# A change to a kernel

A Trainium2 kernel in raw Bass. Each change is traced through the code before it is run; then its result is given, and at the end why.

## The inputs

From the reference program:

~~~python
kernel_name = 'mk_conv_seq_d1_conv_nchw256_07e6e9'
_drawn_inputs = setup_inputs
def setup_inputs(seed: int = 0):
    np.random.seed(seed)
    _w = jnp.asarray
    def _rec_inputs():
        import jax
        import jax.numpy as jnp
        _gk = jax.random.key(seed)
        x = -0.0002422 + 1 * jax.random.normal(jax.random.fold_in(_gk, 1), (64, 256, 64, 25), jnp.float32)
        return x
    x = _rec_inputs()
    def _L0_conv_setup():
        import jax, jax.numpy as jnp
        import numpy as np
        PSP_SIZES = (1, 4, 8, 16)
        def conv1x1(x, w, b):
            return jnp.einsum('bctv,oc->botv', x, w) + b[None, :, None, None]
        def psp(feats):
            n, c, t, v = feats.shape
            f = feats.reshape(n * v, c, t)
            outs = []
            for s in PSP_SIZES:
                p = f.reshape(n * v, c, s, t // s).mean(axis=-1)
                outs.append(p.reshape(n, c, s * v))
            return jnp.concatenate(outs, axis=-1)
        key = jax.random.key(seed)
        ks = jax.random.split(key, 8)
        B, C, T, V = (64, 256, 64, 25)
        C2 = C // 2
        std = 0.02
        return {'x': jax.random.normal(ks[0], (B, C, T, V), dtype=jnp.float32), 'g_w': jax.random.normal(ks[1], (C2, C), dtype=jnp.float32) * std, 'g_b': jnp.zeros((C2,), dtype=jnp.float32), 'theta_w': jax.random.normal(ks[2], (C2, C), dtype=jnp.float32) * std, 'theta_b': jnp.zeros((C2,), dtype=jnp.float32), 'W_w': jax.random.normal(ks[3], (C, C2), dtype=jnp.float32) * std, 'W_b': jnp.zeros((C,), dtype=jnp.float32), 'bn_gamma': jnp.ones((C,), dtype=jnp.float32), 'bn_beta': jnp.zeros((C,), dtype=jnp.float32), 'bn_mean': jnp.zeros((C,), dtype=jnp.float32), 'bn_var': jnp.ones((C,), dtype=jnp.float32)}
    _L0_conv_all = _L0_conv_setup()
    _L0_conv_in = {k: v for k, v in _L0_conv_all.items() if k in ('g_w', 'g_b', 'theta_w', 'theta_b', 'W_w', 'W_b', 'bn_gamma', 'bn_beta', 'bn_mean', 'bn_var', )}
    del _L0_conv_all
    return {
        "x": x,
        "L0_conv_g_w": _L0_conv_in["g_w"],
        "L0_conv_g_b": _L0_conv_in["g_b"],
        "L0_conv_theta_w": _L0_conv_in["theta_w"],
        "L0_conv_theta_b": _L0_conv_in["theta_b"],
        "L0_conv_W_w": _L0_conv_in["W_w"],
        "L0_conv_W_b": _L0_conv_in["W_b"],
        "L0_conv_bn_gamma": _L0_conv_in["bn_gamma"],
        "L0_conv_bn_beta": _L0_conv_in["bn_beta"],
        "L0_conv_bn_mean": _L0_conv_in["bn_mean"],
        "L0_conv_bn_var": _L0_conv_in["bn_var"],
    }
def setup_inputs(seed=0):
    import zlib
    import numpy as np
    out = dict(_drawn_inputs(seed))
    spreads = {'L0_conv_g_b': (0.0, 0.8),
     'L0_conv_theta_b': (0.0, 0.1),
     'L0_conv_W_b': (0.0, 0.1),
     'L0_conv_bn_gamma': (1.0, 0.2),
     'L0_conv_bn_beta': (0.0, 0.1),
     'L0_conv_bn_mean': (0.0, 0.1),
     'L0_conv_bn_var': (1.0, 0.2)}
    factors = {'L0_conv_g_w': 8.0, 'L0_conv_theta_w': 8.0, 'L0_conv_W_w': 8.0}
    for name, (base, spread) in spreads.items():
        noise = np.random.default_rng([zlib.crc32(name.encode()), seed]).standard_normal(out[name].shape)
        drawn = base * np.exp(spread * noise) if base else spread * noise
        out[name] = jnp.asarray(drawn.astype(out[name].dtype))
    for name, factor in factors.items():
        out[name] = (out[name] * factor).astype(out[name].dtype)
    return out
~~~

## The kernel

This version passes the check below. Lines that stand in the diff are not repeated here, as marked.

~~~python
from contextlib import ExitStack
import concourse.bass as bass
from concourse import mybir
F32 = mybir.dt.float32
F32R = mybir.dt.float32r
ALU = mybir.AluOpType
ACT = mybir.ActivationFunctionType
AX = mybir.AxisListType
P = 128
POOLS = (1, 4, 8, 16)
BN_EPS = 1e-5
XBUFS = 3
def psp_nonlocal_kernel(nc, x, g_wT, g_b, theta_wT, theta_b, W_wT, bn_params, out):
    B, C, T, V = x.shape
    C2 = g_wT.shape[1]
    N = T * V
    CH = C // P
    assert C == CH * P and C2 == P and CH == 2
    NC = 4
    CW = N // NC
    S = V * sum(POOLS)
# ... lines 22 to 29 stand in the diff
        at += V * s
    COARSE = level_at[POOLS[-1]][0]
    FINE = V * POOLS[-1]
    ctx = ExitStack()
    with ctx:
        def sb(name, shape, dt=F32):
            return ctx.enter_context(nc.sbuf_tensor(name, shape, dt))
        def sem(name):
            return ctx.enter_context(nc.semaphore(name))
        x_ring = sb("x_ring", [P, XBUFS * CH, N])
        pair_sums = sb("pair_sums", [P, CH, N // 2])
        sums32 = sb("sums32", [P, CH, N // 32])
        pooled = sb("pooled", [P, CH, S])
        phi_hi = sb("phi_hi", [P, 2, SP], F32R)
        phi_lo = sb("phi_lo", [P, 2, SP], F32R)
# ... lines 45 to 52 stand in the diff
        zinv = sb("zinv", [P, ST])
        y_sb = sb("y_sb", [P, N])
        ychunk_max = sb("ychunk_max", [P, NC])
# ... lines 56 to 62 stand in the diff
        Ww_sb = sb("Ww_sb", [P, C])
        Ww_scaled = sb("Ww_scaled", [P, C])
        gb_sb = sb("gb_sb", [P, 1])
        tb_sb = sb("tb_sb", [P, 1])
        bn = sb("bn", [P, 5, CH])
        bn_exp = sb("bn_exp", [P, CH])
        bn_inv = sb("bn_inv", [P, CH])
        bn_a = sb("bn_a", [P, CH])
        bn_c = sb("bn_c", [P, CH])
        ident = sb("ident", [P, P])
        ident_r = sb("ident_r", [P, P], F32R)
# ... lines 74 to 80 stand in the diff
        weights_landed = sem("weights_landed")
        ident_made = sem("ident_made")
        bn_step = sem("bn_step")
        consts_ready = sem("consts_ready")
        pads_cleared = sem("pads_cleared")
        pool_step = sem("pool_step")
        pooled_ready = sem("pooled_ready")
        g_ready = sem("g_ready")
        phi_hi_ready = sem("phi_hi_ready")
        phi_lo_ready = sem("phi_lo_ready")
        gT_ready = sem("gT_ready")
        gT_saved = sem("gT_saved")
        theta_ready = sem("theta_ready")
        theta_hi_ready = sem("theta_hi_ready")
        theta_lo_ready = sem("theta_lo_ready")
        f_ready = sem("f_ready")
        halves_ready = sem("halves_ready")
# ... lines 98 to 105 stand in the diff
        yzinv_ready = sem("yzinv_ready")
        W_scaled_ready = sem("W_scaled_ready")
        o_ready = sem("o_ready")
        res_added = sem("res_added")
        relu_done = sem("relu_done")
        stored = [sem("stored_lower"), sem("stored_upper")]
        x_dram = x.rearrange("b (h p) t v -> b p h (t v)", p=P)
        out_dram = out.rearrange("b (h p) t v -> b h p (t v)", p=P)
        def x_of(b):
            return x_ring[:, bass.ds((b % XBUFS) * CH, CH), :]
        def x_half(b, h):
            return x_ring[:, bass.ds((b % XBUFS) * CH + h, 1), :].rearrange("p o n -> p (o n)")
        def chunk(c, n=1):
# ... lines 119 to 150 stand in the diff
        def _(pool):
            nc.gpsimd.memset(ident[:], 0.0).then_inc(pool_step, 1)
            nc.gpsimd.memset(bn_exp[:], -0.5).then_inc(pool_step, 1)
            pool.wait_ge(pool_step, 2)
            nc.gpsimd.affine_select(out=ident[:], in_=ident[:], compare_op=ALU.not_equal, fill=1.0, base=0,
                                    pattern=[[-1, P]], channel_multiplier=1).then_inc(ident_made, 1)
            pool.wait_ge(bn_step, 1)
            nc.gpsimd.tensor_tensor(bn_inv[:], bn_inv[:], bn_exp[:], ALU.pow).then_inc(bn_step, 1)
            SETUP_STEPS = 2
            STEPS = 5
            def add_pairs(dst, src):
# ... lines 162 to 172 stand in the diff
                add_pairs(level(8), level(16)).then_inc(pool_step, 1)
                pool.wait_ge(pool_step, done + 3)
                add_pairs(level(4), level(8)).then_inc(pool_step, 1)
                pool.wait_ge(pool_step, done + 4)
# ... lines 177 to 187 stand in the diff
                pe.wait_ge(pooled_ready, b + 1)
                for s in reversed(POOLS):
                    lo, hi = level_at[s]
                    li = POOLS.index(s)
                    dst = pair_b[:, 0, 0:FINE] if s == POOLS[-1] else pair_b[:, 1, lo:hi]
                    for h in range(CH):
                        mm = nc.tensor.matmul(dst, gw_level[:, li, h, :], pooled[:, h, lo:hi],
                                              start=(h == 0), stop=(h == CH - 1))
                mm.then_inc(g_ready, 1)
            def transpose_phi(b, parity):
# ... lines 198 to 204 stand in the diff
            def make_theta(b, pair):
# ... lines 206 to 217 stand in the diff
                    dst = f_ps[0:SR, c, 0:CW]
                    hi, lo = phi_hi[:, parity, tile(t)], phi_lo[:, parity, tile(t)]
                    nc.tensor.matmul(dst, hi, theta_hi[:, chunk(c)], start=True, stop=False)
                    nc.tensor.matmul(dst, hi, theta_lo[:, chunk(c)], start=False, stop=False)
# ... lines 222 to 281 stand in the diff
            act.dma_start(tw_sb[:], theta_wT.rearrange("(h p) o -> p h o", p=P)).then_inc(weights_landed, 16)
            act.dma_start(Ww_sb[:], W_wT).then_inc(weights_landed, 16)
            act.dma_start(gb_sb[:], g_b.rearrange("(p o) -> p o", o=1)).then_inc(weights_landed, 16)
            act.dma_start(tb_sb[:], theta_b.rearrange("(p o) -> p o", o=1)).then_inc(weights_landed, 16)
            act.dma_start(bn[:], bn_params).then_inc(weights_landed, 16)
            act.wait_ge(weights_landed, 16 * WEIGHT_DMAS)
            for li, s in enumerate(POOLS):
                last = nc.scalar.mul(gw_level[:, li, :, :], gw_sb[:], float(s) / T)
            last.then_inc(consts_ready, 1)
            act.wait_ge(ident_made, 1)
            nc.scalar.copy(ident_r[:], ident[:]).then_inc(consts_ready, 1)
            def save_phi_hi(b, parity):
                act.wait_ge(g_ready, b + 1)
                nc.scalar.activation(phi_hi[:, parity, COARSE:S], pair_b[:, 0, 0:FINE], ACT.Identity,
                                     bias=gb_sb[:, 0:1])
                nc.scalar.activation(phi_hi[:, parity, 0:COARSE], pair_b[:, 1, 0:COARSE], ACT.Identity,
                                     bias=gb_sb[:, 0:1]).then_inc(phi_hi_ready, 1)
# ... lines 299 to 315 stand in the diff
                                     accum_out=yzsum[:, 0:1]).then_inc(yexp_ready, 1)
# ... lines 317 to 351 stand in the diff
        @block.vector
        def _(dve):
            if SP > S:
                nc.vector.memset(phi_hi[:, :, S:SP].bitcast(F32), 0.0).then_inc(pads_cleared, 1)
                nc.vector.memset(phi_lo[:, :, S:SP].bitcast(F32), 0.0).then_inc(pads_cleared, 1)
            dve.wait_ge(weights_landed, 16 * WEIGHT_DMAS)
            nc.vector.tensor_scalar(bn_inv[:], bn[:, 4, :], BN_EPS, None, ALU.add).then_inc(bn_step, 1)
            dve.wait_ge(bn_step, 2)
            nc.vector.tensor_tensor(bn_a[:], bn_inv[:], bn[:, 1, :], ALU.mult).then_inc(bn_step, 1)
            nc.vector.tensor_tensor(bn_c[:], bn[:, 0, :], bn[:, 3, :], ALU.subtract).then_inc(bn_step, 1)
            dve.wait_ge(bn_step, 4)
            nc.vector.tensor_tensor(bn_c[:], bn_c[:], bn_a[:], ALU.mult).then_inc(bn_step, 1)
            dve.wait_ge(bn_step, 5)
            nc.vector.tensor_tensor(bn_c[:], bn_c[:], bn[:, 2, :], ALU.add).then_inc(consts_ready, 1)
            def low_part(dst, psum, bias, hi):
                return nc.vector.scalar_tensor_tensor(out=dst, in0=psum, scalar=bias, in1=hi,
                                                      op0=ALU.add, op1=ALU.subtract)
            def save_phi_lo(b, parity):
                dve.wait_ge(phi_hi_ready, b + 1)
                low_part(phi_lo[:, parity, COARSE:S], pair_b[:, 0, 0:FINE], gb_sb[:, 0:1],
                         phi_hi[:, parity, COARSE:S].bitcast(F32))
                low_part(phi_lo[:, parity, 0:COARSE], pair_b[:, 1, 0:COARSE], gb_sb[:, 0:1],
                         phi_hi[:, parity, 0:COARSE].bitcast(F32)).then_inc(phi_lo_ready, 1)
# ... lines 375 to 381 stand in the diff
                for half in range(2):
                    dve.wait_ge(f_ready, 2 * (ST * b + t) + half + 1)
                    nc.vector.tensor_reduce(half_max[0:SR, half:half + 1],
                                            f_ps[0:SR, 2 * half:2 * half + 2, 0:CW], AX.XY, ALU.max,
                                            negate=True).then_inc(halves_ready, 1)
                dve.wait_ge(halves_ready, 2 * (ST * b + t + 1))
# ... lines 388 to 396 stand in the diff
                dve.wait_ge(y_saved, 4 * b + 4)
                nc.vector.tensor_reduce(yneg_max[:, 0:1], ychunk_max[:], AX.X, ALU.max,
                                        negate=True).then_inc(ymax_ready, 1)
            def scale_W(b):
                dve.wait_ge(yexp_ready, b + 1)
                nc.vector.reciprocal(yzinv[:, 0:1], yzsum[:, 0:1]).then_inc(yzinv_ready, 1)
# ... lines 403 to 428 stand in the diff
                    if with_last and t < NC:
# ... lines 430 to 450 stand in the diff
                phase(p + 1, 0)
            phase(LAST, LAST % 2, with_next=False)
            for c in range(NC):
                save_y(LAST, c)
            y_maximum(LAST)
            scale_W(LAST)
            for k in range(4):
                residual(LAST, k)
_BN_PARAMS = ("W_b", "bn_gamma", "bn_beta", "bn_mean", "bn_var")
def kernel(**inputs):
    import numpy as _np
    import concourse.bacc as _bacc
    from concourse import mybir as _mybir
    from concourse.bass_utils import run_bass_kernel_spmd as _run
    nc = _bacc.Bacc("TRN2", target_bir_lowering=False, num_devices=1)
    arrays = {"x": _np.ascontiguousarray(inputs["x"])}
    for name in ("g_w", "theta_w", "W_w"):
        arrays[name + "T"] = _np.ascontiguousarray(_np.asarray(inputs["L0_conv_" + name]).T)
    for name in ("g_b", "theta_b"):
        arrays[name] = _np.ascontiguousarray(inputs["L0_conv_" + name])
    stacked = _np.stack([_np.asarray(inputs["L0_conv_" + name]) for name in _BN_PARAMS])
    arrays["bn_params"] = _np.ascontiguousarray(stacked.reshape(len(_BN_PARAMS), -1, P).transpose(2, 0, 1))
    aps = {n: nc.dram_tensor("in_" + n, a.shape, _mybir.dt.from_np(a.dtype), kind="ExternalInput").ap()
           for n, a in arrays.items()}
    out = nc.dram_tensor("out", arrays["x"].shape, _mybir.dt.float32, kind="ExternalOutput").ap()
    psp_nonlocal_kernel(nc, aps["x"], aps["g_wT"], aps["g_b"], aps["theta_wT"], aps["theta_b"], aps["W_wT"],
                        aps["bn_params"], out)
    r = _run(nc, [{"in_" + n: a for n, a in arrays.items()}], core_ids=[0])
    return r.results[0]["out"]
~~~

## The check

Each version is built for the chip and then run in the instruction-level simulator with its race detector on. The run must end, and the outputs must be finite and agree with the reference within bounds. A version can fail by a data race, a semaphore race, a deadlock, NaN or inf, wrong values, a read of memory that it has not written, or a refusal by the build. The simulator fills memory that was never written with NaN and refuses most reads of bytes that still belong to an earlier tile.

## Change 1, to the kernel above

~~~diff
--- before.py
+++ after.py
@@ -22,8 +22,13 @@
     ST = -(-S // P)
     SR = -(-S // ST)
     SP = ST * SR
+    GT = 2
+    GC = ST // GT
+    GROUPS = NC * GC
+    SLOTS = 4
+    EARLY = 4
     BANK = 512
-    assert CW <= BANK and N == NC * CW
+    assert CW <= BANK and N == NC * CW and ST == GC * GT and GROUPS % SLOTS == 0
     level_at, at = {}, 0
     for s in POOLS:
         level_at[s] = (at, at + V * s)
@@ -45,8 +50,11 @@
         theta_hi = sb("theta_hi", [P, N], F32R)
         theta_lo = sb("theta_lo", [P, N], F32R)
         gT = sb("gT", [P, 2, ST * P])
-        gT_scaled = sb("gT_scaled", [P, ST * P])
+        gT_hi = sb("gT_hi", [P, ST * P], F32R)
+        gT_lo = sb("gT_lo", [P, ST * P], F32R)
         probs = sb("probs", [P, 2, ST, N])
+        probs_hi = sb("probs_hi", [P, SLOTS, GT, CW], F32R)
+        probs_lo = sb("probs_lo", [P, SLOTS, GT, CW], F32R)
         neg_max = sb("neg_max", [P, ST])
         half_max = sb("half_max", [P, 2])
         zsum = sb("zsum", [P, ST])
@@ -56,7 +64,6 @@
         yneg_max = sb("yneg_max", [P, 1])
         yzsum = sb("yzsum", [P, 1])
         yzinv = sb("yzinv", [P, 1])
-        o_sb = sb("o_sb", [P, CH, N])
         gw_sb = sb("gw_sb", [P, CH, C2])
         gw_level = sb("gw_level", [P, len(POOLS), CH, C2])
         tw_sb = sb("tw_sb", [P, CH, C2])
@@ -74,7 +81,9 @@
         f_ps = ctx.enter_context(nc.psum_tensor("f_ps", [P, NC, BANK], F32))
         pair_a = ctx.enter_context(nc.psum_tensor("pair_a", [P, 2, BANK], F32))
         pair_b = ctx.enter_context(nc.psum_tensor("pair_b", [P, 2, BANK], F32))
-        pairs = (pair_a, pair_b)
+        f_back = f_ps[:, 2:4, :]
+        theta_ps = (pair_a, pair_b)
+        out_ps = (pair_a, pair_a, pair_a, f_back)
         TPB = ST // 2
         assert ST % 2 == 0 and TPB * P <= BANK and FINE <= BANK and COARSE <= BANK
         x_landed = [sem("x_landed_even"), sem("x_landed_odd")]
@@ -98,8 +107,11 @@
         max_ready = sem("max_ready")
         probs_ready = sem("probs_ready")
         zinv_ready = sem("zinv_ready")
-        gT_scaled_ready = sem("gT_scaled_ready")
-        y_ready = sem("y_ready")
+        gT_hi_step = sem("gT_hi_step")
+        gT_parts_ready = sem("gT_parts_ready")
+        group_hi_ready = sem("group_hi_ready")
+        group_lo_ready = sem("group_lo_ready")
+        group_used = sem("group_used")
         y_saved = sem("y_saved")
         ymax_ready = sem("ymax_ready")
         yexp_ready = sem("yexp_ready")
@@ -119,32 +131,38 @@
             return slice(c * CW, (c + n) * CW)
         def tile(t):
             return slice(t * SR, (t + 1) * SR)
+        def group_of(g, parity):
+            t = GT * (g % GC)
+            return probs[0:SR, parity, t:t + GT, chunk(g // GC)]
         WEIGHT_DMAS = 6
         LAST = B - 1
         block = ctx.enter_context(nc.Block())
+        def landed(eng, b, parity, turn):
+            eng.wait_ge(x_landed[parity], 2 * 16 * turn)
         @block.sync
         def _(sp):
             def load_x(b, parity):
-                sp.dma_start(x_of(b), x_dram[b]).then_inc(x_landed[parity], 16)
-            def store(b, h):
-                sp.wait_ge(relu_done, 4 * b + 2 * h + 2)
-                sp.dma_start(out_dram[b, h], o_sb[:, h, :]).then_inc(stored[h], 16)
+                for h in range(CH):
+                    if type(b) is not int or b >= XBUFS:
+                        sp.wait_ge(stored[h], 16 * (b - XBUFS + 1))
+                    sp.dma_start(x_half(b, h), x_dram[b, :, h]).then_inc(x_landed[parity], 16)
+            def store(b):
+                for h in range(CH):
+                    sp.wait_ge(relu_done, 4 * b + 2 * h + 2)
+                    sp.dma_start(out_dram[b, h], x_half(b, h)).then_inc(stored[h], 16)
             load_x(0, 0)
             load_x(1, 1)
-            def store_and_load(p, parity):
-                store(p - 1, 0)
-                sp.wait_ge(res_added, 4 * p)
-                load_x(p + 2, parity)
-                store(p - 1, 1)
-            sp.wait_ge(x_landed[0], 16)
+            landed(sp, 0, 0, 1)
             load_x(2, 0)
             with sp.Fori(1, LAST - 3, 2) as p:
-                store_and_load(p, 1)
-                store_and_load(p + 1, 0)
-            store_and_load(LAST - 2, 1)
+                store(p - 1)
+                load_x(p + 2, 1)
+                store(p)
+                load_x(p + 3, 0)
+            store(LAST - 3)
+            load_x(LAST, 1)
             for b in (LAST - 2, LAST - 1, LAST):
-                for h in range(CH):
-                    store(b, h)
+                store(b)
             for h in range(CH):
                 sp.wait_ge(stored[h], 16 * B)
         @block.gpsimd
@@ -162,11 +180,12 @@
                 return nc.gpsimd.tensor_tensor(dst, src[:, :, 0::2], src[:, :, 1::2], ALU.add)
             def level(s):
                 return pooled[:, :, level_at[s][0]:level_at[s][1]]
-            def pool_batch(b, parity, loads):
+            def pool_batch(b, parity, turn):
                 done = SETUP_STEPS + STEPS * b
-                pool.wait_ge(x_landed[parity], 16 * loads)
+                landed(pool, b, parity, turn)
                 add_pairs(pair_sums[:], x_of(b)).then_inc(pool_step, 1)
-                pool.wait_ge(g_ready, b)
+                if type(b) is not int or b > 0:
+                    pool.wait_ge(g_ready, b)
                 pool.wait_ge(pool_step, done + 1)
                 add_pairs(level(16), pair_sums).then_inc(pool_step, 1)
                 pool.wait_ge(pool_step, done + 2)
@@ -177,11 +196,27 @@
                 add_pairs(sums32[:], level(4)).then_inc(pool_step, 1)
                 pool.wait_ge(pool_step, done + 5)
                 add_pairs(level(1), sums32).then_inc(pooled_ready, 1)
+            def group_lo(b, g, parity):
+                pool.wait_ge(group_hi_ready, GROUPS * b + g + 1)
+                nc.gpsimd.tensor_tensor(probs_lo[0:SR, g % SLOTS], group_of(g, parity),
+                                        probs_hi[0:SR, g % SLOTS].bitcast(F32),
+                                        ALU.subtract).then_inc(group_lo_ready, 1)
+            def phase(p, parity, turn, with_last=True, with_next=True):
+                if with_last:
+                    for g in range(SLOTS, GROUPS):
+                        group_lo(p - 1, g, 1 - parity)
+                if with_next:
+                    pool_batch(p + 1, 1 - parity, turn)
+                for g in range(SLOTS):
+                    group_lo(p, g, parity)
             pool_batch(0, 0, 1)
-            pool_batch(1, 1, 1)
-            with pool.Fori(2, B, 2) as b:
-                pool_batch(b, 0, b // 2 + 1)
-                pool_batch(b + 1, 1, b // 2 + 1)
+            phase(0, 0, 1, with_last=False)
+            with pool.Fori(1, LAST, 2) as p:
+                phase(p, 1, (p + 1) // 2 + 1)
+                phase(p + 1, 0, (p + 1) // 2 + 1)
+            phase(LAST, LAST % 2, 0, with_next=False)
+            for g in range(SLOTS, GROUPS):
+                group_lo(LAST, g, LAST % 2)
         @block.tensor
         def _(pe):
             def make_g(b):
@@ -198,7 +233,7 @@
                 pe.wait_ge(phi_hi_ready, b + 1)
                 pe.wait_ge(phi_lo_ready, b + 1)
                 for t in range(ST):
-                    dst = pair_b[0:SR, t // TPB, (t % TPB) * P:(t % TPB + 1) * P]
+                    dst = f_ps[0:SR, t // TPB, (t % TPB) * P:(t % TPB + 1) * P]
                     nc.tensor.matmul(dst, phi_hi[:, parity, tile(t)], ident_r[:], start=True, stop=False)
                     mm = nc.tensor.matmul(dst, phi_lo[:, parity, tile(t)], ident_r[:], start=False, stop=True)
                 mm.then_inc(gT_ready, 1)
@@ -206,12 +241,17 @@
                 for c in range(2):
                     for h in range(CH):
                         cols = x_half(b, h)[:, chunk(2 * pair + c)]
-                        mm = nc.tensor.matmul(pairs[pair][:, c, 0:CW], tw_sb[:, h, :], cols,
+                        mm = nc.tensor.matmul(theta_ps[pair][:, c, 0:CW], tw_sb[:, h, :], cols,
                                               start=(h == 0), stop=(h == CH - 1))
                 mm.then_inc(theta_ready, 1)
             def scores(b, t, parity):
-                pe.wait_ge(probs_ready, ST * b + t)
+                if t > 0:
+                    pe.wait_ge(probs_ready, ST * b + t)
                 for c in range(NC):
+                    if t == 0 and c == 0:
+                        pe.wait_ge(gT_saved, b + 1)
+                    if t == 0 and c == 2 and (type(b) is not int or b > 1):
+                        pe.wait_ge(res_added, 4 * (b - 1))
                     if t == 0 and c % 2 == 0:
                         pe.wait_ge(theta_hi_ready, 2 * b + c // 2 + 1)
                         pe.wait_ge(theta_lo_ready, 2 * b + c // 2 + 1)
@@ -222,60 +262,79 @@
                     mm = nc.tensor.matmul(dst, lo, theta_hi[:, chunk(c)], start=False, stop=True)
                     if c % 2 == 1:
                         mm.then_inc(f_ready, 1)
-            def make_y(b, c, parity):
+            def make_y(b, c):
                 if c == 0:
-                    pe.wait_ge(gT_scaled_ready, b + 1)
-                    pe.wait_ge(res_added, 4 * b)
+                    pe.wait_ge(gT_parts_ready, b + 1)
                 if c >= 2:
                     pe.wait_ge(y_saved, 4 * b + c - 1)
-                for t in range(ST):
-                    mm = nc.tensor.matmul(pair_a[:, c % 2, 0:CW], gT_scaled[0:SR, t * P:(t + 1) * P],
-                                          probs[0:SR, parity, t, chunk(c)], start=(t == 0), stop=(t == ST - 1))
-                mm.then_inc(y_ready, 1)
+                for q in range(GC):
+                    g = GC * c + q
+                    pe.wait_ge(group_hi_ready, GROUPS * b + g + 1)
+                    pe.wait_ge(group_lo_ready, GROUPS * b + g + 1)
+                    for i in range(GT):
+                        t = GT * q + i
+                        dst = pair_a[:, c % 2, 0:CW]
+                        hi, lo = gT_hi[0:SR, t * P:(t + 1) * P], gT_lo[0:SR, t * P:(t + 1) * P]
+                        p_hi, p_lo = probs_hi[0:SR, g % SLOTS, i], probs_lo[0:SR, g % SLOTS, i]
+                        nc.tensor.matmul(dst, hi, p_hi, start=(t == 0), stop=False)
+                        nc.tensor.matmul(dst, lo, p_hi, start=False, stop=False)
+                        mm = nc.tensor.matmul(dst, hi, p_lo, start=False, stop=(t == ST - 1))
+                    mm.then_inc(group_used, 1)
             def make_out(b, k):
                 h, pair = k // 2, k % 2
-                if k >= 2:
-                    pe.wait_ge(res_added, 4 * b + k - 1)
                 for c in range(2):
-                    mm = nc.tensor.matmul(pairs[pair][:, c, 0:CW], Ww_scaled[:, h * P:(h + 1) * P],
+                    mm = nc.tensor.matmul(out_ps[k][:, c, 0:CW], Ww_scaled[:, h * P:(h + 1) * P],
                                           y_sb[:, chunk(2 * pair + c)], start=True, stop=True)
                 mm.then_inc(o_ready, 1)
-            def phase(p, parity, with_last=True, with_next=True):
+            def end_of_phase(p, parity, with_last, with_next):
+                if with_next:
+                    make_g(p + 1)
+                if with_last:
+                    pe.wait_ge(yexp_ready, p)
+                    pe.wait_ge(W_scaled_ready, p)
+                    if with_next:
+                        pe.wait_ge(theta_hi_ready, 2 * (p + 1) + 1)
+                        pe.wait_ge(theta_lo_ready, 2 * (p + 1) + 1)
+                    make_out(p - 1, 0)
+                    pe.wait_ge(res_added, 4 * (p - 1) + 1)
+                    make_out(p - 1, 1)
+                if with_next:
+                    if type(p) is not int or p >= 0:
+                        pe.wait_ge(probs_ready, ST * (p + 1))
+                    transpose_phi(p + 1, 1 - parity)
+                    make_theta(p + 1, 1)
+                if with_last:
+                    pe.wait_ge(res_added, 4 * (p - 1) + 2)
+                    make_out(p - 1, 2)
+                    if type(p) is not int or p < B:
+                        pe.wait_ge(probs_ready, ST * (p + 1))
+                    make_out(p - 1, 3)
+            def phase(p, parity, turn=0, with_last=True, with_next=True):
                 for t in range(ST):
                     scores(p, t, parity)
                     if with_last and t < NC:
-                        make_y(p - 1, t, 1 - parity)
-                    if with_next and t == ST - 2:
-                        make_g(p + 1)
-                convolve_and_out(p, parity, with_last, with_next)
-            def convolve_and_out(p, parity, with_last, with_next):
-                if with_next:
-                    transpose_phi(p + 1, 1 - parity)
-                    if with_last:
-                        pe.wait_ge(y_saved, 4 * p)
-                    make_theta(p + 1, 0)
-                    pe.wait_ge(gT_saved, p + 2)
-                    make_theta(p + 1, 1)
-                if with_last:
-                    pe.wait_ge(yexp_ready, p)
-                    pe.wait_ge(W_scaled_ready, p)
-                    for k in range(4):
-                        if k < 2 and with_next:
-                            pe.wait_ge(theta_hi_ready, 2 * (p + 1) + k + 1)
-                            pe.wait_ge(theta_lo_ready, 2 * (p + 1) + k + 1)
-                        make_out(p - 1, k)
+                        make_y(p - 1, t)
+                    if with_next and t == NC:
+                        if with_last:
+                            pe.wait_ge(y_saved, 4 * p)
+                        landed(pe, p + 1, 1 - parity, turn)
+                        make_theta(p + 1, 0)
+                end_of_phase(p, parity, with_last, with_next)
             pe.wait_ge(consts_ready, 3)
-            pe.wait_ge(x_landed[0], 16)
-            make_g(0)
-            convolve_and_out(-1, 1, False, True)
-            phase(0, 0, with_last=False)
-            with pe.Fori(1, LAST, 2) as p:
-                phase(p, 1)
-                phase(p + 1, 0)
+            landed(pe, 0, 0, 1)
+            make_theta(0, 0)
+            end_of_phase(-1, 1, False, True)
+            phase(0, 0, 1, with_last=False)
+            phase(1, 1, 2)
+            phase(2, 0, 2)
+            with pe.Fori(3, LAST, 2) as p:
+                phase(p, 1, (p + 1) // 2 + 1)
+                phase(p + 1, 0, (p + 1) // 2 + 1)
             phase(LAST, LAST % 2, with_next=False)
             for c in range(NC):
-                make_y(LAST, c, LAST % 2)
-            convolve_and_out(B, 0, True, False)
+                make_y(LAST, c)
+            pe.wait_ge(y_saved, 4 * B)
+            end_of_phase(B, 0, True, False)
         @block.scalar
         def _(act):
             act.dma_start(gw_sb[:], g_wT.rearrange("(h p) o -> p h o", p=P)).then_inc(weights_landed, 16)
@@ -299,17 +358,23 @@
             def save_gT(b, parity):
                 act.wait_ge(gT_ready, b + 1)
                 nc.scalar.copy(gT[0:SR, parity, :].rearrange("p (a n) -> p a n", a=2),
-                               pair_b[0:SR, :, 0:TPB * P]).then_inc(gT_saved, 1)
+                               f_ps[0:SR, 0:2, 0:TPB * P]).then_inc(gT_saved, 1)
             def save_theta_hi(b, pair):
                 act.wait_ge(theta_ready, 2 * b + pair + 1)
                 nc.scalar.activation(theta_hi[:, chunk(2 * pair, 2)].rearrange("p (c n) -> p c n", c=2),
-                                     pairs[pair][:, :, 0:CW], ACT.Identity,
+                                     theta_ps[pair][:, :, 0:CW], ACT.Identity,
                                      bias=tb_sb[:, 0:1]).then_inc(theta_hi_ready, 1)
             def exponentials(b, t, parity):
                 act.wait_ge(max_ready, ST * b + t + 1)
                 nc.scalar.activation(probs[0:SR, parity, t, :].rearrange("p (c n) -> p c n", c=NC),
                                      f_ps[0:SR, :, 0:CW], ACT.Exp, bias=neg_max[0:SR, t:t + 1],
                                      accum_out=zsum[0:SR, t:t + 1]).then_inc(probs_ready, 1)
+            def group_hi(b, g, parity):
+                if g < SLOTS:
+                    act.wait_ge(probs_ready, ST * (b + 1))
+                else:
+                    act.wait_ge(group_used, GROUPS * b + g - SLOTS + 1)
+                nc.scalar.copy(probs_hi[0:SR, g % SLOTS], group_of(g, parity)).then_inc(group_hi_ready, 1)
             def y_exponentials(b):
                 act.wait_ge(ymax_ready, b + 1)
                 nc.scalar.activation(y_sb[:], y_sb[:], ACT.Exp, bias=yneg_max[:, 0:1],
@@ -317,35 +382,53 @@
             def relu(b, k):
                 h, pair = k // 2, k % 2
                 act.wait_ge(res_added, 4 * b + k + 1)
-                cols = o_sb[:, h, chunk(2 * pair, 2)]
+                cols = x_half(b, h)[:, chunk(2 * pair, 2)]
                 nc.scalar.activation(cols, cols, ACT.Relu, bias=bn_c[:, h:h + 1],
                                      scale=bn_a[:, h:h + 1]).then_inc(relu_done, 1)
+            def later_groups(b, c, parity):
+                for g in range(SLOTS + GC * c, min(SLOTS + GC * (c + 1), GROUPS)):
+                    group_hi(b, g, parity)
             def phase(p, parity, with_last=True, with_next=True):
                 for t in range(ST):
                     if t == ST - 1 and with_next:
-                        save_gT(p + 1, 1 - parity)
+                        act.wait_ge(f_ready, 2 * ST * (p + 1))
+                        save_theta_hi(p + 1, 0)
                     exponentials(p, t, parity)
+                    if with_last and t < NC:
+                        later_groups(p - 1, t, 1 - parity)
                     if with_last and t == NC - 1:
                         y_exponentials(p - 1)
-                    if with_next and t == ST - 2:
-                        save_phi_hi(p + 1, 1 - parity)
-                if with_next:
-                    for pair in range(2):
-                        save_theta_hi(p + 1, pair)
-                if with_last:
-                    for k in range(4):
-                        relu(p - 1, k)
+                if with_next:
+                    save_phi_hi(p + 1, 1 - parity)
+                if with_last:
+                    relu(p - 1, 0)
+                group_hi(p, 0, parity)
+                if with_last:
+                    relu(p - 1, 1)
+                if with_next:
+                    save_gT(p + 1, 1 - parity)
+                group_hi(p, 1, parity)
+                if with_next:
+                    save_theta_hi(p + 1, 1)
+                group_hi(p, 2, parity)
+                if with_last:
+                    relu(p - 1, 2)
+                group_hi(p, 3, parity)
+                if with_last:
+                    relu(p - 1, 3)
             act.wait_ge(pads_cleared, 2)
+            save_theta_hi(0, 0)
             save_phi_hi(0, 0)
             save_gT(0, 0)
-            for pair in range(2):
-                save_theta_hi(0, pair)
+            save_theta_hi(0, 1)
             phase(0, 0, with_last=False)
             act.wait_ge(consts_ready, 3)
             with act.Fori(1, LAST, 2) as p:
                 phase(p, 1)
                 phase(p + 1, 0)
             phase(LAST, LAST % 2, with_next=False)
+            for c in range(NC):
+                later_groups(LAST, c, LAST % 2)
             y_exponentials(LAST)
             for k in range(4):
                 relu(LAST, k)
@@ -375,7 +458,7 @@
             def save_theta_lo(b, pair):
                 dve.wait_ge(theta_hi_ready, 2 * b + pair + 1)
                 low_part(theta_lo[:, chunk(2 * pair, 2)].rearrange("p (c n) -> p c n", c=2),
-                         pairs[pair][:, :, 0:CW], tb_sb[:, 0:1],
+                         theta_ps[pair][:, :, 0:CW], tb_sb[:, 0:1],
                          theta_hi[:, chunk(2 * pair, 2)].bitcast(F32).rearrange("p (c n) -> p c n", c=2)
                          ).then_inc(theta_lo_ready, 1)
             def maxima(b, t):
@@ -388,9 +471,7 @@
                 nc.vector.tensor_tensor(neg_max[0:SR, t:t + 1], half_max[0:SR, 0:1], half_max[0:SR, 1:2],
                                         ALU.min).then_inc(max_ready, 1)
             def save_y(b, c):
-                dve.wait_ge(y_ready, 4 * b + c + 1)
-                if c == 0:
-                    dve.wait_ge(o_ready, 4 * b)
+                dve.wait_ge(group_used, GROUPS * b + GC * (c + 1))
                 nc.vector.tensor_scalar(y_sb[:, chunk(c)], pair_a[:, c % 2, 0:CW], 1.0, None, ALU.mult,
                                         ALU.max, accum_out=ychunk_max[:, c:c + 1]).then_inc(y_saved, 1)
             def y_maximum(b):
@@ -403,26 +484,32 @@
                 dve.wait_ge(yzinv_ready, b + 1)
                 nc.vector.tensor_scalar(Ww_scaled[:], Ww_sb[:], yzinv[:, 0:1], None,
                                         ALU.mult).then_inc(W_scaled_ready, 1)
-            def scale_gT(b, parity):
-                dve.wait_ge(probs_ready, ST * (b + 1))
-                nc.vector.reciprocal(zinv[0:SR, :], zsum[0:SR, :]).then_inc(zinv_ready, 1)
+            def scale_gT(b, parity, lot):
+                tiles = range(EARLY) if lot == 0 else range(EARLY, ST)
+                dve.wait_ge(probs_ready, ST * b + tiles[-1] + 1)
+                span = slice(tiles[0], tiles[-1] + 1)
+                nc.vector.reciprocal(zinv[0:SR, span], zsum[0:SR, span]).then_inc(zinv_ready, 1)
                 dve.wait_ge(gT_saved, b + 1)
-                dve.wait_ge(zinv_ready, b + 1)
-                for t in range(ST):
+                dve.wait_ge(zinv_ready, 2 * b + lot + 1)
+                for t in tiles:
                     cols = slice(t * P, (t + 1) * P)
-                    last = nc.vector.tensor_scalar(gT_scaled[0:SR, cols], gT[0:SR, parity, cols],
+                    last = nc.vector.tensor_scalar(gT_hi[0:SR, cols], gT[0:SR, parity, cols],
                                                    zinv[0:SR, t:t + 1], None, ALU.mult)
-                last.then_inc(gT_scaled_ready, 1)
+                last.then_inc(gT_hi_step, 1)
+                dve.wait_ge(gT_hi_step, 2 * b + lot + 1)
+                for t in tiles:
+                    cols = slice(t * P, (t + 1) * P)
+                    last = nc.vector.scalar_tensor_tensor(out=gT_lo[0:SR, cols], in0=gT[0:SR, parity, cols],
+                                                          scalar=zinv[0:SR, t:t + 1],
+                                                          in1=gT_hi[0:SR, cols].bitcast(F32),
+                                                          op0=ALU.mult, op1=ALU.subtract)
+                if lot == 1:
+                    last.then_inc(gT_parts_ready, 1)
             def residual(b, k):
                 h, pair = k // 2, k % 2
                 dve.wait_ge(o_ready, 4 * b + k + 1)
-                if k % 2 == 0:
-                    dve.wait_ge(stored[h], 16 * b)
-                nc.vector.tensor_tensor(
-                    o_sb[:, h, chunk(2 * pair, 2)].rearrange("p (c n) -> p c n", c=2),
-                    pairs[pair][:, :, 0:CW],
-                    x_half(b, h)[:, chunk(2 * pair, 2)].rearrange("p (c n) -> p c n", c=2),
-                    ALU.add).then_inc(res_added, 1)
+                cols = x_half(b, h)[:, chunk(2 * pair, 2)].rearrange("p (c n) -> p c n", c=2)
+                nc.vector.tensor_tensor(cols, out_ps[k][:, :, 0:CW], cols, ALU.add).then_inc(res_added, 1)
             def phase(p, parity, with_last=True, with_next=True):
                 for t in range(ST):
                     maxima(p, t)
@@ -430,21 +517,27 @@
                         save_y(p - 1, t)
                     if with_last and t == NC - 1:
                         y_maximum(p - 1)
-                    if t == ST - 2:
+                    if t == NC:
                         if with_last:
                             scale_W(p - 1)
-                        if with_next:
-                            save_phi_lo(p + 1, 1 - parity)
-                if with_next:
-                    for pair in range(2):
-                        save_theta_lo(p + 1, pair)
-                scale_gT(p, parity)
-                if with_last:
-                    for k in range(4):
-                        residual(p - 1, k)
+                        scale_gT(p, parity, 0)
+                if with_next:
+                    save_theta_lo(p + 1, 0)
+                if with_last:
+                    residual(p - 1, 0)
+                if with_next:
+                    save_phi_lo(p + 1, 1 - parity)
+                if with_last:
+                    residual(p - 1, 1)
+                scale_gT(p, parity, 1)
+                if with_next:
+                    save_theta_lo(p + 1, 1)
+                if with_last:
+                    residual(p - 1, 2)
+                    residual(p - 1, 3)
+            save_theta_lo(0, 0)
             save_phi_lo(0, 0)
-            for pair in range(2):
-                save_theta_lo(0, pair)
+            save_theta_lo(0, 1)
             phase(0, 0, with_last=False)
             with dve.Fori(1, LAST, 2) as p:
                 phase(p, 1)
~~~

### Trace

1. Hunks in order.
 - Constants: GT=2, GC=3, GROUPS=12, SLOTS=4, EARLY=4 (T=64, V=25, N=1600, CW=400, S=725, ST=6, SR=121, LAST=63).
 - SBUF: gT_scaled becomes gT_hi/gT_lo; probs_hi/probs_lo are added; o_sb goes.
 - PSUM: names theta_ps=(pair_a, pair_b), out_ps=(pair_a ×3, f_back), f_back = f_ps banks 2-3.
 - Semaphores: gT_scaled_ready and y_ready go; gT_hi_step, gT_parts_ready, group_hi_ready, group_lo_ready, group_used come.
 - SP: half loads, stores out of x_ring.
 - Pool: group_lo, phases.
 - PE: transposes into f_ps 0-1, new waits in scores, make_y in three products, end_of_phase.
 - ACT: group_hi, new order, in-place relu.
 - DVE: scale_gT in two lots, in-place residual, `o_ready` and `stored` waits removed.

2. Space. In bytes per partition: x_ring 38400, pair_sums 6400, sums32 400, pooled 5800, phi 11616, theta 12800, gT 6144, gT_hi/lo 6144, probs 76800, probs_hi/lo 25600, y_sb 6400, weights about 8200, identities 1024, small ones a few hundred. The sum is near 206000, against about 208 KiB usable (the Trainium skill's SBUF page: 224 KiB less 16 KiB). It fits by more than 5 KiB. PSUM is 4+2+2 = 8 banks.

3. Loads. Each batch adds 32 to x_landed[parity] and `landed` waits 32*turn. Could load b+2 fill the count of load b? Load 2 is issued after `landed(sp, 0, 0, 1)`. Load 3 waits stored ≥ 16, so it follows relu(0,·), which follows make_out(0,·) in phase 1, after Pool and PE waited for x(1). Turns: p=1 gives batch 2, turn 2; p+1=2 gives batch 3, turn 2; p=61 gives batch 63, turn 32. SP's loop runs p=1..59; last trip stores 58 and 59 and loads 61 and 62; then store 60, load 63 (waits 16*61), stores 61 to 63. Counts agree.

4. x_ring in place. Residual(b) writes x(b) in phase b+1; pooling and theta of b ran in phase b-1, before the o_ready it waits for. Store waits relu_done 4b+2h+2, reload waits stored[h]. Ordered.

5. Group slots. group_hi(b,g≥4) waits group_used 12b+g-3, so g=4 waits for group 0. For g<4, the last user of the slot is group (b-1, g+8); ACT has already passed y_exponentials(b-1), whose ymax_ready rests on y_saved and so on group_used 12b. group_lo waits group_hi_ready, and PE waits for both before using the slot. `mm.then_inc(group_used, 1)` stands inside the q loop, so 3 per chunk; save_y waits 12b+3(c+1). Consistent. Indices: group_of(g) gives t=2*(g%3), chunk g//3, matching g=3c+q, t=2q+i.

6. Possible cycle in a middle phase, p=5. PE's make_y(4,1) needs groups 3-5; ACT issues 4-6 after exponentials(5,0). PE's theta(6,0) waits y_saved 20, from save_y(4,3) at t=3. At the end ACT goes phi_hi, relu 0, group 0, relu 1, gT, group 1, theta_hi 1, group 2, relu 2, group 3, relu 3; DVE and PE follow in the same direction. No cycle.

7. gT parts. Lot 0 of scale_gT(p) writes gT_hi tiles 0-3 at t=4. save_y(p-1,3) has already waited group_used 12p on DVE, so make_y(p-1) has finished. zinv_ready counts 2b+lot+1. Operands lie in SBUF from partition 0. No fault.

8. f_ps. Transposes into banks 0-1 wait probs_ready 6(p+1); scores(p+1,0) waits gT_saved. Banks 2-3: make_out(p-1,3) waits probs_ready, and scores(p,0) at c=2 has `pe.wait_ge(res_added, 4 * (b - 1))` for b>1; for b≤1 no residual exists. Good.

9. y_sb. The removed o_ready wait in save_y: DVE's residual(p-1,3) already waited o_ready 4p before save_y(p,0). Covered.

10. pair_a now carries theta 0, y and out 0, 1, 2. make_out(p-1,0) waits theta_hi/lo_ready 2(p+1)+1; make_out 1 and 2 wait res_added +1 and +2. Who holds make_y off residual(·,2)? The old `pe.wait_ge(res_added, 4 * b)` in make_y at c==0 is gone. In a looped phase p, make_y(p-1,0) follows scores(p,0), whose c=2 wait is res_added ≥ 4(p-1): residual(p-2,2) has finished. That closes every phase up to 63.

11. The tail has no scores. PE after `phase(LAST, ..., with_next=False)`: end_of_phase(63) waits res_added 250, issues make_out(62,2) into pair_a banks 0 and 1, waits probs_ready 384, issues make_out(62,3) into f_back. Next is make_y(63,0), writing `pair_a[:, 0, 0:CW]` with start=True. Its waits are:
 - gT_parts_ready ≥ 64. DVE's order in phase 63 is residual(62,0), residual(62,1), scale_gT(63,1), residual(62,2), residual(62,3). The increment comes before residual(62,2).
 - group_hi_ready and group_lo_ready ≥ 757. ACT issues group_hi(63,0) after relu(62,0), needing res_added 249 only. Pool's group_lo follows from that.
 Groups 1 and 2 add relu(62,1), res_added 250. relu(62,2), needing 251, stands before group 3 only, so it protects bank 1 (c=1) and not bank 0. probs_ready 384 says nothing of the residual.

12. So PE's write of pair_a bank 0 by make_y(63,0) and DVE's read of that bank by residual(62,2) have no ordering path. make_out(62,3) merely takes time in between; it gives no order. The skill's PSUM page says the chip does not arbitrate two engines on one bank and quadrant, so this is a fault as well as a possible overwrite.

13. Remaining tail. `pe.wait_ge(y_saved, 4 * B)` guards make_out(63,0); make_out(63,3) after res_added 254 follows residual(62,3). Nothing further is found.

14. Weighing. Deadlock, space and values show no fault. The one gap is step 11: the wait that used to separate y from the previous batch's third output now lives in scores, which the tail never calls. A detector that goes by ordering should report it near the end of the run; if it went only by observed overlap, timing might hide it. The forecast is a data race on pair_a bank 0.

Verdict before the run: it fails with a data race (chance of passing: 10 in 100).

### Result

The version failed with a data race.

~~~text
PsumBankConflict: PSUM bank conflict (core 0): DVE READ(pair_a) and the earlier PE WRITE(pair_a) both use PSUM bank 4, partitions 0-31, and nothing orders them: the earlier instruction is PE instruction #11446 and engine DVE is only synchronized with PE instructions through #11438.
Prior Instruction I-2031 :  PE Matmult out=[dt.float32@pair_a_set:[[1024, 128], [1, 400]]] in=[dt.float32r@probs_lo_set+400:[[3200, 121], [1, 400]], dt.float32r@gT_hi_set+128:[[768, 121], [1, 128]]] start_tensor_calc=False stop_tensor_calc=False tile_size=(128, 128) tile_position=(0, 0)  update:S[group_used]++1
Current Instruction I-3125 : DVE TensorTensor wait:S[o_ready]>=251 out=[dt.float32@x_ring_set+8000:[[9600, 128], [1, 800]]] in=[dt.float32@pair_a_set:[[1024, 128], [512, 2], [1, 400]], dt.float32@x_ring_set+8000:[[9600, 128], [1, 800]]] op=AluOpType.add  update:S[res_added]++1
~~~

## Trying a fix

Step 11 found this fault. The prior matmul, with probs_lo_set+400 and gT_hi_set+128, is make_y(63,0), group 0, tile 1. The DVE read, S[o_ready]>=251 with x_ring_set+8000, is residual(62,2). PE needs a residual wait in the tail, where scores is never called; looped phases already have one.

~~~diff
--- before.py
+++ after.py
@@ -332,4 +332,5 @@
                 phase(p + 1, 0, (p + 1) // 2 + 1)
             phase(LAST, LAST % 2, with_next=False)
+            pe.wait_ge(res_added, 4 * LAST)
             for c in range(NC):
                 make_y(LAST, c)
~~~

The count 4 * LAST is 252, reached by residual(62,3), which follows residual(62,2) on DVE, so both reads end before make_y(63,0) writes pair_a. No deadlock should follow: PE has already issued make_out(62,3), and neither residual needs the tail's y. Increment 253 depends on make_out(63,0), behind the new wait, so the count is not contested. The remaining risk is a second fault in the last stretch, which the first run did not reach. Chance of passing: 91 in 100.

The patched version passed the check.

The patched version passed, though it was not run on a chip. The new wait cures the fault: PE starts the tail's first `make_y` only after `residual(62, 2)`. It adds slightly more order than needed, since 252 also covers `residual(62, 3)`, which reads `f_back`. On the same line 251 would order both banks of `pair_a` (not run). What it gives up is overlap of that last read with the tail's y. The looped phases stay as the change wrote them.

## Why change 1 failed

Two engines on one PSUM bank and quadrant must be ordered. The rule comes from the message and the Trainium skill's PSUM page. Before the change, `pe.wait_ge(res_added, 4 * b)` in `make_y` gave that order in every call, the tail's included. A chip would be exposed too: a collision, or y read in place of the third output (not run).

The trace in hindsight. Steps 11 and 12 decided it, and they hold: the message's PSUM bank 4 is bank 0 of `pair_a`, after the four banks of `f_ps`. One slip stands in step 3: "p=61 gives batch 63, turn 32". Phase 61 pools batch 62; phase 62, the second half of that trip, pools batch 63. Both use turn 32, so nothing rests on it. The first run settles step 14's doubt that timing "might hide it": the detector reported it. The patched version's pass bears out step 13, which found nothing further in the tail.

To carry over. When a wait guarding the reuse of a buffer is dropped because another function's wait covers it, check every place that calls the function which held it. In an unrolled tail, as here, that function may still run while the covering one no longer does.
